# A change to a kernel

A Trainium2 kernel in raw Bass for eight cores. Each change is traced through the code before it is run; then its result is given, and at the end why.

## The inputs

From the reference program:

~~~python
kernel_name = 'mk_seq_postln_d1_jaxref_2048_489fbf'
def setup_inputs(seed: int = 0):
    np.random.seed(seed)
    _w = jnp.asarray
    def _L0_attn_setup():
        import jax, jax.numpy as jnp
        import numpy as np
        B, S, H = (4, 2048, 2048)
        key = jax.random.key(seed)
        k1, k2, k3 = jax.random.split(key, 3)
        xav_qkv = float(np.sqrt(6.0 / (H + 3 * H)))
        xav_out = float(np.sqrt(6.0 / (H + H)))
        return {'hidden_states': jax.random.normal(k1, (B, S, H), dtype=jnp.float32), 'w_qkv': jax.random.uniform(k2, (3 * H, H), minval=-xav_qkv, maxval=xav_qkv, dtype=jnp.float32), 'b_qkv': jnp.zeros((3 * H,), dtype=jnp.float32), 'w_out': jax.random.uniform(k3, (H, H), minval=-xav_out, maxval=xav_out, dtype=jnp.float32), 'b_out': jnp.zeros((H,), dtype=jnp.float32)}
    _L0_attn_in = _L0_attn_setup()
    def _L0_ffn_setup():
        import jax, jax.numpy as jnp
        import numpy as np
        B, S, D, H = (8, 4096, 2048, 5120)
        def ternarize_weight(w):
            abs_mean = jnp.maximum(jnp.mean(jnp.abs(w)), 1e-05)
            thr = 0.7 * abs_mean
            one = jnp.ones((), dtype=w.dtype)
            q = jnp.where(w > thr, one, jnp.where(w < -thr, -one, jnp.zeros((), dtype=w.dtype)))
            return w + jax.lax.stop_gradient(q * abs_mean - w)
        key = jax.random.key(seed)
        k1, k2, k3 = jax.random.split(key, 3)
        x = jax.random.normal(k1, (B, S, D), dtype=jnp.float32)
        w_fc = jax.random.normal(k2, (H, D), dtype=jnp.float32) / np.sqrt(D).astype(np.float32)
        w_proj = jax.random.normal(k3, (D, H), dtype=jnp.float32) / np.sqrt(H).astype(np.float32)
        return {'x': x, 'w_fc': w_fc, 'w_proj': w_proj}
    _L0_ffn_in = _L0_ffn_setup()
    _d = {
        "L0_attn_hidden_states": _L0_attn_in["hidden_states"],
        "L0_attn_w_qkv": _L0_attn_in["w_qkv"],
        "L0_attn_b_qkv": _L0_attn_in["b_qkv"],
        "L0_attn_w_out": _L0_attn_in["w_out"],
        "L0_attn_b_out": _L0_attn_in["b_out"],
        "L0_ffn_w_fc": _L0_ffn_in["w_fc"],
        "L0_ffn_w_proj": _L0_ffn_in["w_proj"],
    }
    _x0 = _d["L0_attn_hidden_states"]
    _d["L0_attn_hidden_states"] = jax.random.normal(jax.random.fold_in(jax.random.key(seed), 1), (8, 2048, 2048), dtype=_x0.dtype)
    del _x0
    return _d
~~~

## The kernel

This version passes the check below. Parts that the changes do not touch are left out, as marked.

~~~python
import contextlib
import numpy as np
import concourse.bass as bass
import concourse.mybir as mybir
from concourse.bass_utils import run_bass_kernel_spmd
F32 = mybir.dt.float32
BF16 = mybir.dt.bfloat16
FP16 = mybir.dt.float16
FP8 = mybir.dt.float8e4
AL = mybir.AluOpType
AF = mybir.ActivationFunctionType
AX = mybir.AxisListType
KB = 1024
ENGINES = ("sync", "gpsimd", "scalar", "vector", "tensor")
ENGSEM = {"vector": "sV", "scalar": "sA", "gpsimd": "sG", "tensor": "sP"}
ORDER = (1, 6, 7, 5, 2, 3, 4)
BANK = {1: 0, 2: 0, 6: 1, 5: 1, 3: 1, 7: 2, 4: 2}
OPENS = (1, 6, 7)
SLICED = (1, 2, 4, 5, 7, 6, 3)
# ... lines 20 to 24 left out
class Prog:
    def __init__(self, nc):
        self.nc = nc
        self.queue = {e: [] for e in ENGINES}
        self.total = {}
    def op(self, eng, fn, waits=(), mark=True):
        tok = None
        waits = list(waits)
        if mark:
            sem = ENGSEM[eng]
            n = self.total.get(sem, 0)
            if eng != "tensor" and n > 1:
                waits.append((sem, n - 1))
            self.total[sem] = n + 1
            tok = (sem, n + 1)
        self.queue[eng].append((fn, [t for t in waits if t is not None],
                                (tok[0], 1) if mark else None))
        return tok
    def dma(self, eng, out, in_, sem, waits=()):
        self.total[sem] = self.total.get(sem, 0) + 16
        self.queue[eng].append((lambda e: e.dma_start(out=out, in_=in_),
                                [t for t in waits if t is not None], (sem, 16)))
        return (sem, self.total[sem])
    def finalize(self):
        nc = self.nc
        handles = {}
        with contextlib.ExitStack() as stack:
            for name in self.total:
# ... lines 53 to 71 left out
def build_core():
# ... lines 73 to 93 left out
    y1s = scratch("y1s", [2, 7, 128, 8192])
# ... lines 95 to 102 left out
    def region(name, off, size):
        assert off + size <= AREA, (name, off)
        ap = nc.alloc_sbuf_tensor_at(name, [128, size // 2], BF16, offset=base + off).ap()
        regions.append((off, size, ap))
    def at(off, n, dt, of=None):
        size = 4 if dt == F32 else 1 if dt == FP8 else 2
        for r_off, r_size, ap in regions:
            if of is not None and of != r_off:
                continue
            if r_off <= off and off + n * size <= r_off + r_size:
                part = ap[:, (off - r_off) // 2:(off - r_off + n * size) // 2]
                return part if dt == BF16 else part.bitcast(dt)
        raise AssertionError((off, n))
# ... lines 116 to 132 left out
    RM0 = 192 * KB
# ... lines 134 to 138 left out
    for k in range(2):
        region("cp%d" % k, SRCP0 + 8 * KB * k, 8 * KB)
    region("sums", SUM0, 8 * KB)
    region("stg", STG0, 16 * KB)
    region("rm", RM0, 12 * KB)
    pb = [nc.alloc_psum_tensor("pb%d" % i, [128, 512], F32).ap() for i in range(8)]
    P = Prog(nc)
    P.op("gpsimd", lambda e: e.memset(idn, 0.0))
    t_idn = P.op("gpsimd", lambda e: e.affine_select(
        out=idn, in_=idn, compare_op=AL.not_equal, fill=1.0, base=0,
        pattern=[[-1, 128]], channel_multiplier=1), waits=[("sG", P.total["sG"])])
# ... lines 150 to 161 left out
    def stage_store(i, n, outs_ins, waits, held=()):
        toks = None
        for out, in_ in outs_ins:
            toks = P.dma("gpsimd", out, in_, "dG%d" % i, waits=waits)
        for k in range(i, i + n):
            stage_free[k] = [toks] + list(held)
        return toks
    def all_stages():
        return [t for free in stage_free for t in free]
    def engines_now():
        return [(x, P.total[x]) for x in ("sV", "sA", "sG")]
    ready = {}
    done = set()
    def stored(key, tok):
        have = ready.setdefault(key, {})
        have[tok[0]] = max(have.get(tok[0], 0), tok[1])
    def when(key):
        assert key in done, key
        return list(ready[key].items())
    sums = [at(SUM0 + 2 * KB * i, 512, F32) for i in range(4)]
    sum_half = [at(SUM0 + KB * i, 256, F32) for i in range(4)]
    def stage_place(kind, width, hi_dt, key, store_aps, parts=2):
        def place(p):
            i, free = stage_take()
            raw = STG0 + 2 * KB * i
            if kind == "A":
                vh = at(raw, 1024, hi_dt).rearrange("p (a h c) -> p a h c", a=parts, h=2)[:, :, 0, :]
                vl = at(raw, 1024, BF16).rearrange("p (a h c) -> p a h c", a=parts, h=2)[:, :, 1, :]
            else:
                vh = at(raw, 2 * width, hi_dt)[:, 0:width]
                vl = at(raw, 2 * width, BF16)[:, width:2 * width]
            def commit(t):
                stored(key, stage_store(i, 1, store_aps(p, at(raw, 2 * width, BF16)), [t]))
            return vh, vl, free, commit
        return place
    def pieces(src, toks, kind, place, buf, split=False):
        (s11, s12, s21, s22), (t11, t12, t21, t22) = src, toks
# ... lines 199 to 250 left out
    def run_all(gen):
        try:
            while True:
                next(gen)
        except StopIteration as e:
            return e.value
    def to_b(dst, kt):
        def aps(p, sl):
            return [(dst[p - 1, :, kt * 1024:(kt + 1) * 1024], sl)]
        return aps
    def to_a_tokens(dst, kt):
        def aps(p, sl):
            return [(dst[:, p - 1, :, kt * 512:(kt + 1) * 512].rearrange("q p c -> p q c"),
                     sl.rearrange("p (q c) -> p q c", q=2))]
        return aps
    def to_a_rows(dst, kt):
        def aps(p, sl):
            return [(dst[:, p - 1, :, kt * 256:(kt + 1) * 256].rearrange("j p c -> p j c"),
                     sl.rearrange("p (j c) -> p j c", j=4))]
        return aps
    srcp = [at(SRCP0 + 8 * KB * i, 2048, F32) for i in range(2)] + [at(RM0 + 4 * KB, 2048, F32)]
    srcp_free = [[], []]
    srcp_pos = [0]
    class Task:
# ... lines 275 to 279 left out
        def load(self):
# ... lines 281 to 289 left out
        def start(self):
            self.load()
# ... lines 292 to 296 left out
    def task_step():
        t = tasks[0]
        if t.gen is None:
            t.start()
            if len(tasks) > 1 and tasks[1].loaded is None and (
                    tasks[1].src_wait is None or tasks[1].src_wait in done):
                if srcp_free[srcp_pos[0]] is not None:
                    tasks[1].load()
# ... lines 305 to 319 left out
    def ensure(key):
        while key not in done:
            assert tasks, key
            task_step()
    def prep_body(kind, key, store_aps):
        def body(i, tok):
            t = yield from pieces(blocks_of(i), [tok] * 4, kind,
                                  stage_place(kind, 512, BF16, key, store_aps), sums)
            return [t, (ENGSEM["scalar"], P.total["sA"])]
        return body
    def prep_task(kind, src, key, store_aps, last, eng="gpsimd"):
        return Task([key] if last else [], src, prep_body(kind, key, store_aps), load_eng=eng)
    def x_tasks():
        return [prep_task("B", xt_in[1, kt], ("x", 1), to_b(xs, kt), kt == 7) for kt in range(8)]
    def wo_tasks(ob):
        return [prep_task("B", wo_in[ob, kt], ("wo", ob), to_b(wos[ob], kt), kt == 7)
                for kt in range(8)]
    def abs_task(src, c, key):
# ... lines 338 to 343 left out
        return Task([key] if key else [], src, body)
    abs_tok = [None]
    misc_free = [[], []]
    thr_tok = [None, None]
    def tern_stats(w):
# ... lines 349 to 351 left out
        def part2():
            t1 = P.op("tensor", lambda e: e.matmul(
                pb[7][:, 0:1], ones, col(CABS + w), start=True, stop=True),
                waits=[t, t_const] + misc_free[1])
            t2 = P.op("vector", lambda e: e.tensor_scalar(
                col(CMEAN + w), pb[7][:, 0:1], INV_N, EPS, op0=AL.mult, op1=AL.max), waits=[t1])
            misc_free[1] = [t2]
            P.op("vector", lambda e: e.tensor_single_scalar(
                col(CTHR + w), col(CMEAN + w), 0.7, op=AL.mult), waits=[t2])
            t3 = P.op("vector", lambda e: e.tensor_single_scalar(
                col(CNTHR + w), col(CMEAN + w), -0.7, op=AL.mult), waits=[t2])
            thr_tok[w] = t3
            if w == 1:
                t4 = P.op("vector", lambda e: e.tensor_tensor(
                    col(CS), col(CMEAN), col(CMEAN), op=AL.mult), waits=[t2])
                t5 = P.op("vector", lambda e: e.tensor_tensor(
                    col(CS), col(CS), col(CMEAN + 1), op=AL.mult), waits=[t4])
                thr_tok[1] = t5
        later(2, part2)
    def tern_task(w, src, key, kind, dst_q, last):
        def body(i, tok):
            a, fa = stage_take()
            q = at(STG0 + 2 * KB * a, 2048, FP8)
# ... lines 375 to 379 left out
            s = at(STG0 + 2 * KB * b, 2048, FP8)
# ... lines 381 to 394 left out
            stored(key, stage_store(a, 1, [(dst_q[0], q.rearrange("p (r c) -> p r c", r=4))], [t2], [t5]))
            stored(key, stage_store(b, 1, [(dst_q[1], s.rearrange("p (r c) -> p r c", r=4))], [t5]))
            yield 6.0
            return [t2]
        return Task([key] if last else [], src, body)
    def tern_fc(quad, kg):
        d = fcs[quad][:, :, kg * 512:(kg + 1) * 512]
        return tern_task(0, wfc_in[quad, kg], ("fc", quad), "A",
                         (d[0:4].rearrange("r p c -> p r c"), d[4:8].rearrange("r p c -> p r c")),
                         kg == 3)
    def tern_pr(db, kt):
        d = prs[db][:, :, kt * 512:(kt + 1) * 512]
        return tern_task(1, wpr_in[db, kt], ("pr", db), "B",
# ... lines 408 to 411 left out
    def later(n, fn):
        deferred.append((unit_no[0] + n, fn))
# ... lines 414 to 419 left out
    rm = [at(RM0, 1024, F32), at(RM0 + 4 * KB, 1024, F32)]
    racc = at(RM0 + 8 * KB, 1024, F32)
# ... lines 422 to 426 left out
    def softmax_task(qb, kt):
        def body(i, tok):
# ... lines 429 to 438 left out
            else:
                g = P.op("gpsimd", lambda e: e.tensor_tensor(
                    racc, racc, e0[:, 0:1024], op=AL.add), waits=[t, ("sG", P.total["sG"])])
# ... lines 442 to 445 left out
            t2 = yield from pieces((c[0], c[2], c[1], c[3]), [t] * 4, "A", stage_place(
                "A", 512, FP16, ("e", qb), to_a_tokens(es[qb], kt)), sums)
            if kt == 7:
                later(3, lambda: row_sums(qb, g))
            return [t2, g, (ENGSEM["scalar"], P.total["sA"])]
        return Task([("e", qb)] if kt == 7 else [], ss[qb, kt], body, src_wait=("s", qb))
    def row_sums(qb, g):
        t = None
        for c in range(8):
            t = P.op("tensor", lambda e, c=c: e.matmul(
                pb[6][:, c:c + 1], racc[:, 128 * c:128 * (c + 1)], ones[:, 0:1],
                start=True, stop=True), waits=([g] + misc_free[0]) if c == 0 else (),
                mark=(c == 7))
        racc_free[0] = [t]
        t2 = P.op("vector", lambda e: e.reciprocal(col(RINV + 8 * qb, 8), pb[6][:, 0:8]), waits=[t])
        misc_free[0] = [t2]
        rinv_tok[qb] = t2
        done.add(("rinv", qb))
    def max_part1(qb):
        t = None
        for c in range(8):
            b = 6 + c // 4
            t = P.op("tensor", lambda e, c=c, b=b: e.transpose(
                pb[b][:, 128 * (c % 4):128 * (c % 4 + 1)], rm[qb][:, 128 * c:128 * (c + 1)], idn),
                waits=[rm_tok[qb], t_idn] + misc_free[b - 6], mark=(c % 4 == 3))
            if c % 4 == 3:
                m = P.op("vector", lambda e, b=b, c=c: e.tensor_reduce(
                    col(MCOL + 4 * (b - 6), 4), pb[b].rearrange("p (c k) -> p c k", c=4),
                    axis=AX.X, op=AL.max), waits=[t])
                misc_free[b - 6] = [m]
        for c in range(8):
            m = P.op("vector", lambda e, c=c: e.tensor_single_scalar(
                racc[:, 128 * c:128 * (c + 1)], idn, col(MCOL + c), op=AL.mult),
                waits=[m, t_idn] + racc_free[0] if c == 0 else ())
        later(2, lambda: max_part2(qb, m, t))
    def max_part2(qb, m, tp):
        toks = []
        for b in (6, 7):
            t = P.op("tensor", lambda e, b=b: e.matmul(
                pb[b], ones, racc[:, 512 * (b - 6):512 * (b - 5)], start=True, stop=True),
                waits=[m, t_const] + misc_free[b - 6])
            t2 = P.op("scalar", lambda e, b=b: e.copy(
                rm[qb][:, 512 * (b - 6):512 * (b - 5)], pb[b]), waits=[t, tp])
            misc_free[b - 6] = [t2]
            toks.append(t2)
        racc_free[0] = [t]
        mb_tok[qb] = toks
        n = sum(1 for x in tasks if x.loaded is not None)
        tasks[n:n] = [softmax_task(qb, kt) for kt in range(8)]
    bslots16 = {p: B0 + 16 * KB * i for i, p in enumerate(ORDER)}
    srce = [[at(SRCE0 + 8 * KB * g + 2 * KB * i, 512, F32) for i in range(4)] for g in range(2)]
    srce_all = [at(SRCE0 + 8 * KB * g, 2048, F32) for g in range(2)]
    srce_free = [[], []]
    bank_ok = {}
    state = [dict(), dict()]
    def cadd(p, g, tok, c, bias):
        s = state[g]
        x, y, w = pb[3 * g], pb[3 * g + 1], pb[3 * g + 2]
# ... lines 504 to 510 left out
        if p == 1:
            s["t1"] = P.op("scalar", lambda e: e.copy(c[1], x), waits=[tok] + srce_free[g])
            bank_ok[(g, 0)] = [s["t1"]]
        elif p == 6:
            s["u2"] = add3(c[2], y, b1, c[1], [tok, s["t1"]] + srce_free[g])
            bank_ok[(g, 1)] = [s["u2"]]
        elif p == 7:
            s["p7"] = tok
        elif p == 5:
            t = add3(c[3], y, b1, c[1], [tok])
            bank_ok[(g, 1)] = [t]
            s["c22"] = P.op("vector", lambda e: e.tensor_tensor(c[3], w, c[3], op=AL.add),
                            waits=[t, s["p7"]])
            bank_ok[(g, 2)] = [s["c22"]]
        elif p == 3:
            s["c12"] = add3(c[1], y, b0, c[1], [tok])
            bank_ok[(g, 1)] = [s["c12"]]
        elif p == 4:
            s["c21"] = P.op("vector", lambda e: e.tensor_tensor(c[2], w, c[2], op=AL.add),
                            waits=[tok])
            bank_ok[(g, 2)] = [s["c21"]]
    def c11_copy(g, tok, c, bias):
        s = state[g]
        if bias:
            s["c11"] = P.op("scalar", lambda e: e.activation(
                c[0], pb[3 * g], AF.Identity, bias=bias[0]), waits=[tok, t_bqkv])
        else:
            s["c11"] = P.op("scalar", lambda e: e.copy(c[0], pb[3 * g]), waits=[tok])
        bank_ok[(g, 0)] = [s["c11"]]
    def to_operand(kind, key, place, bias_of=None):
        def run(p, g, tok):
# ... lines 542 to 544 left out
            if p == 2:
                c11_copy(g, tok, c, bias)
            if p == 4:
                s = state[g]
                toks = [s["c11"], s["c12"], s["c21"], s["c22"]]
                o = (0, 1, 2, 3) if kind == "B" else (0, 2, 1, 3)
                t = run_all(pieces([c[i] for i in o], [toks[i] for i in o], kind,
                                   stage_place(kind, 512, BF16, key, place(g)), sums))
                srce_free[g] = [t, (ENGSEM["scalar"], P.total["sA"])]
        return run
    def to_scores(qb, kt_of, first):
        def run(p, g, tok):
            c = srce[g]
            cadd(p, g, tok, c, None)
            if p == 2:
                c11_copy(g, tok, c, None)
            if p == 4:
                s = state[g]
                a = srce_all[g]
                toks = [s["c11"], s["c12"], s["c21"], s["c22"]]
                t = P.dma("gpsimd", ss[qb, kt_of(g)], a, "dS%d" % g, waits=toks)
                stored(("s", qb), t)
                if first and g == 0:
                    m = P.op("vector", lambda e: e.tensor_tensor(
                        rm[qb], a[:, 0:1024], a[:, 1024:2048], op=AL.max), waits=toks + rm_guard)
                else:
                    m = P.op("vector", lambda e: e.tensor_tensor(
                        rm[qb], rm[qb], a[:, 0:1024], op=AL.max), waits=toks + [rm_tok[qb]])
# ... lines 573 to 577 left out
    yt = [[at(SRCP0 + 4 * KB * (2 * g + i), 1024, F32) for i in range(2)] for g in range(2)]
    yt_free = [[[], []], [[], []]]
    bout_t = at(SUM0 + 4 * KB, 1024, F32)
# ... lines 581 to 585 left out
    def row_scale(rt, rs, nmr):
# ... lines 587 to 591 left out
        t = P.op("vector", lambda e: e.scalar_tensor_tensor(
            col(nmr + rt), col(MV), -1.0, col(rs + rt), op0=AL.mult, op1=AL.mult), waits=[t])
# ... lines 594 to 599 left out
    def to_rows(tile_of, scale_of, c_waits, finish):
        def run(p, g, tok):
# ... lines 602 to 604 left out
            def fold(i, j, ap, t):
                y = tile_of(g, i, j)
                return P.op("vector", lambda e: e.scalar_tensor_tensor(
                    y, ap, scale_of(g, i), y, op0=AL.mult, op1=AL.add), waits=[t] + c_waits(g, i))
            if p == 2:
                t = fold(0, 0, pb[3 * g], tok)
                bank_ok[(g, 0)] = [t]
# ... lines 612 to 621 left out
    def out_step(qb, qh, ob):
        loaded = {}
        got = {}
        def begin():
            if qh == 0 and qb == 0:
                bout_tok[0] = P.dma("gpsimd", bout_t, bout_in[:, ob * 1024:(ob + 1) * 1024], "dD",
                                    waits=bout_free[0])
            for g in range(2):
                for i in range(2):
                    r0 = rows_of(qb, i, 2 * qh + g)
# ... lines 632 to 634 left out
        def begin2():
            for g in range(2):
                for i in range(2):
                    loaded[(g, i)] = P.op("vector", lambda e, g=g, i=i: e.tensor_tensor(
                        yt[g][i], yt[g][i], bout_t, op=AL.add),
                        waits=[loaded[(g, i)], bout_tok[0]])
            bout_free[0] = [loaded[(1, 1)]]
        def finish(g, i, j, t):
            jt = 2 * qh + g
            rt = qb * 8 + i * 4 + jt
            stats(rt, 2 * ob + j, yt[g][i][:, 512 * j:512 * (j + 1)], t)
            got[(g, i)] = got.get((g, i), 0) + 1
            if got[(g, i)] == 2:
                r0 = rows_of(qb, i, jt)
                t = P.dma("gpsimd", yraw[r0:r0 + 128, ob * 1024:(ob + 1) * 1024], yt[g][i],
                          "dW%d%d" % (g, i), waits=[t])
                yt_free[g][i] = [t, bn_tok[rt]]
                stored(("y", qb, qh), t)
                if ob == 1:
                    ln1_tok[rt] = row_scale(rt, RS1, NMR1)
                    if (g, i) == (1, 1):
                        done.add(("y", qb, qh))
                        later(2, lambda: add_y1t(qb, qh))
        run = to_rows(lambda g, i, j: yt[g][i][:, 512 * j:512 * (j + 1)], lambda g, i: col(RINV + qb * 8 + i * 4 + 2 * qh + g),
# ... lines 659 to 674 stand in the diff
        v = yin[i].rearrange("p (r i c) -> p r i c", r=4, i=2)
        for r in range(4):
            r0 = rows_of(sb, r // 2, 2 * qh + r % 2)
            src = yraw[r0:r0 + 128, :].rearrange("p (i c) -> p i c", i=2)[
                :, :, 128 * kt:128 * kt + 128]
            y["tok"] = P.dma("sync", v[:, r], src, "dI%d" % i,
                             waits=(yin_free[i] + when(("y", sb, qh))) if r == 0 else ())
    def y1t_norm(y):
        t = yin[y["slot"]]
        for r in range(4):
            rt = y["sb"] * 8 + (r // 2) * 4 + 2 * y["qh"] + r % 2
            y["ok"] = P.op("scalar", lambda e, r=r, rt=rt: e.activation(
                t[:, 256 * r:256 * (r + 1)], t[:, 256 * r:256 * (r + 1)], AF.Identity,
                bias=col(NMR1 + rt), scale=col(RS1 + rt)), waits=[y["tok"], ln1_tok[rt]])
    def y1t_turn(y):
        sb, qh, kt = y["sb"], y["qh"], y["kt"]
        key = ("y1", sb)
        v = yin[y["slot"]].rearrange("p (r i c) -> p r i c", r=4, i=2)
        pt = None
        for i in range(2):
            for r in range(4):
# ... lines 696 to 727 stand in the diff
                task_step()
    def to_hidden(sb, quad):
        def run(p, g, tok):
            c = srce[g]
# ... lines 732 to 742 stand in the diff
                act(1, "c12")
            elif p == 4:
                act(2, "c21")
                t = run_all(pieces([c[0], c[2], c[1], c[3]],
                                   [s["c11"], s["c21"], s["c12"], s["c22"]], "A", stage_place(
                                       "A", 512, BF16, ("h", sb),
                                       to_a_rows(hs[sb], 2 * quad + g), 4), sums))
                srce_free[g] = [t, (ENGSEM["scalar"], P.total["sA"])]
        return run
    SRCE2 = 162 * KB
    zt_off = [178 * KB + 2 * KB * k for k in range(7)] + [140 * KB]
    zt_free = [[[] for _ in range(4)] for _ in range(2)]
    a2_off = (192 * KB, 152 * KB, 120 * KB)
    B2_AT = [10 * KB * k for k in range(12)] + [142 * KB, 130 * KB]
    def ffn2_step(sb, jt):
        loaded = {}
        got = [0, 0]
        def begin():
            for i in range(2):
                r0 = rows_of(sb, i, jt)
                for k in range(4):
                    loaded[(i, k)] = P.dma("gpsimd", zt[i][k], yraw[r0:r0 + 128, 512 * k:512 * (k + 1)],
                                           "dZ%d%d" % (i, k), waits=zt_free[i][k])
        def begin2():
# ... lines 767 to 800 left out
    srce2 = [[at(SRCE2 + 8 * KB * g + 2 * KB * k, 512, F32) for k in range(4)] for g in range(2)]
    zt = [[at(zt_off[4 * i + k], 512, F32) for k in range(4)] for i in range(2)]
    b2 = {(p, d): at(B2_AT[2 * i + d], 10240, FP8) for i, p in enumerate(ORDER) for d in range(2)}
    a2 = [at(a2_off[k], 5120, BF16) for k in range(3)]
    regions[:] = main_regions
    steps = []
    def full_a(slot, g, kt, hl, dt=BF16):
        return at(slot, 4096, dt)[:, kt * 512 + hl * 256 + g * 128:kt * 512 + hl * 256 + g * 128 + 128]
    def full_b(slot, kt, hl, dt=BF16):
        return at(slot, 8192, dt)[:, kt * 1024 + hl * 512:kt * 1024 + hl * 512 + 512]
    def step(kind, akey, asrc, bkey, bsrc, run, begin=None, begin2=None, budget=0.0, y1t=0,
             ahi=BF16, bhi=BF16, after=None):
        steps.append(dict(kind=kind, akey=akey, asrc=asrc, bkey=bkey, bsrc=bsrc, run=run,
                          begin=begin, begin2=begin2, budget=budget, y1t=y1t, ahi=ahi, bhi=bhi, after=after))
    def bias_cols(quad):
        return lambda g: (bqkv[:, 4 * quad + g:4 * quad + g + 1],
                          bqkv[:, 4 * quad + 2 + g:4 * quad + 2 + g + 1])
    for qb in range(2):
        for sb in range(2):
            for qh in range(2):
                last = (sb, qh) == (1, 1)
                def after(qb=qb):
                    done.add(("s", qb))
                    later(3, lambda: max_part1(qb))
                step("full", ("k", sb), lambda p, sb=sb, qh=qh: ks[sb, qh, p - 1], ("q", qb),
                     lambda p, qb=qb: qs[qb, p - 1],
                     to_scores(qb, lambda g, sb=sb, qh=qh: sb * 4 + qh * 2 + g, (sb, qh) == (0, 0)),
                     budget=6.0, after=after if last else None)
    for ob in range(2):
        for sb in range(2):
            for qh in range(2):
                last = (sb, qh) == (1, 1)
                step("full", ("v", sb), lambda p, sb=sb, qh=qh: vs[sb, qh, p - 1], ("wo", ob),
                     lambda p, ob=ob: wos[ob, p - 1],
                     to_operand("B", ("u", ob),
                                lambda g, ob=ob, sb=sb, qh=qh: to_b(us[ob], sb * 4 + qh * 2 + g)),
                     budget=6.0, after=(lambda ob=ob: done.add(("u", ob))) if last else None)
    for ob in range(2):
        for qb in range(2):
            for qh in range(2):
                begin, begin2, run = out_step(qb, qh, ob)
                step("full", ("e", qb), lambda p, qb=qb, qh=qh: es[qb, qh, p - 1], ("u", ob),
                     lambda p, ob=ob: us[ob, p - 1], run, begin=begin, begin2=begin2,
                     budget=0.0, y1t=1.4 if ob else 0, ahi=FP16)
# ... lines 845 to 851 stand in the diff
        for jt in range(4):
            begin, begin2, run = ffn2_step(sb, jt)
            step("pr", ("h", sb), lambda p, sb=sb, jt=jt: hs[sb, jt, p - 1], ("pr", 1),
                 lambda p: None, run, begin=begin, begin2=begin2)
    n_abs = [(wfc_in[q, k], 4 * q + k) for q in range(10) for k in range(4)] + \
        [(wpr_in[d, k], 40 + 20 * d + k) for d in range(2) for k in range(20)]
    def abs_group(w):
        return [abs_task(src, c, ("abs", w) if c == 40 * w + 39 else None)
                for src, c in n_abs[40 * w:40 * w + 40]]
    def stats_task(w):
        def body(i, tok):
            tern_stats(w)
            yield 0.5
            return []
        return Task([], None, body)
    background = [(t, 7.6) for t in x_tasks()]
    background += [(t, 1.5) for t in abs_group(0)] + [(stats_task(0), 0.0)]
    background += [(t, 7.6) for t in wo_tasks(0)]
    background += [(t, 1.5) for t in abs_group(1)] + [(stats_task(1), 0.0)]
    background += [(t, 7.6) for t in wo_tasks(1)]
    background += [(tern_fc(q, k), 6.0) for q in range(10) for k in range(4)]
    groups = [(sb, quad, g) for sb in range(2) for quad in range(12) for g in range(2)]
    cell_at = [[A0 + 2 * KB * i for i in range(7)],
               [A0 + 14 * KB + 2 * KB * i for i in range(5)] + [RM0, RM0 + 2 * KB]]
    acell = [{p: at(cell_at[j][i], 1024, BF16) for i, p in enumerate(SLICED)} for j in range(2)]
# ... lines 877 to 881 left out
    def weight_gen(n, i, tok):
# ... lines 883 to 888 left out
        return pieces(src, [tok] * 4, "A", place, sum_tiles("A", src, sums[0]), split=True)
    def tokens_gen(kt, i, tok, buf, free):
        def place(p):
            slot = bslots16[p]
            def commit(t):
                bpiece[(p, kt)] = t
            return full_b(slot, kt, 0), full_b(slot, kt, 1), free, commit
        src = blocks_of(i)
        return pieces(src, [tok] * 4, "B", place, buf)
# ... lines 898 to 900 left out
    for n in range(4 * len(groups) // 2):
        spare = min(spare + (4.5 if n % 2 else 3.0), 12.0)
        mine = []
        while background and spare > 0 and n > 2:
            t, cost = background.pop(0)
            spare -= cost
            mine.append(t)
        per_unit.append(mine)
        order += [("t", t) for t in mine if t.src is not None]
        if n + 2 < 2 * len(groups):
            order.append(("w", n + 2))
    loaded_raw = []
    def raw_ahead(k):
        while len(loaded_raw) < min(k, len(order)):
            kind, x = order[len(loaded_raw)]
            src = xt_in[0, x] if kind == "x" else x.src if kind == "t" else None
            if kind == "w":
                sb, quad, g = groups[x // 2]
                src = wqkv_in[quad, g, x % 2]
            i = len(loaded_raw) % 3
            loaded_raw.append((i, P.dma("sync", srcp[i], src, "dR%d" % i, waits=raw_free[i])))
# ... lines 922 to 927 left out
    def raw_done(i, toks):
        raw_free[i] = toks
        raw_ahead(next_raw[0] + 2)
    def last_ops():
        return [("sV", P.total["sV"]), ("sA", P.total["sA"])]
    set_free = [[], []]
    raw_ahead(3)
    for kind, x in order[:10]:
        i, tok = raw_next()
        if kind == "x":
            run_all(tokens_gen(x, i, tok, srce[x % 2], set_free[x % 2]))
            set_free[x % 2] = last_ops()
        else:
            run_all(weight_gen(x, i, tok))
# ... lines 942 to 944 left out
    def load_half(src, key, p, half, tok):
        t = P.dma("sync", at(bslots16[p] + 8 * KB * half, 4096, BF16),
                  src[:, 4096 * half:4096 * (half + 1)], "d%s%d" % ("BH"[half], p),
                  waits=[tok] + when(key))
# ... lines 949 to 951 left out
    def run_pending():
        while pending:
            c, toks, kind, key, aps, end = pending.pop(0)
            o = (0, 1, 2, 3) if kind == "B" else (0, 2, 1, 3)
            src = [c[0][i] for i in o]
            t = run_all(pieces(src, [toks[i] for i in o], kind, stage_place(kind, 512, BF16, key, aps),
                               sum_tiles(kind, src, sums[1])))
            srce_free[c[1]] = [t, ("sA", P.total["sA"])]
            if end:
                done.add(key)
    for n in range(2 * len(groups)):
        unit_no[0] = n - 2 * len(groups)
        run_deferred()
        sb, quad, g = groups[n // 2]
        half = n % 2
        for p in SLICED:
            ops = []
            slot = bslots16[p]
            for k in range(4):
# ... lines 971 to 974 left out
                if k == 0:
                    w.append(cell_ok[(n, p)])
                    if half == 0:
                        w += bank_of_free.get(p, [])
                ops += [(ah, full_b(slot, kt, 0), w), (ah, full_b(slot, kt, 1), ()),
                        (al, full_b(slot, kt, 0), ())]
            for k, (lhs, rhs, w) in enumerate(ops):
                t = P.op("tensor", lambda e, lhs=lhs, rhs=rhs, p=p, go=(half == 0 and k == 0),
                         end=(half == 1 and k == 11): e.matmul(
                             pb[p - 1], lhs, rhs, start=go, stop=end, skip_group_check=True),
                         waits=w, mark=(k == 11))
            used[(n, p)] = t
        if sb == 0 and quad == 11 and g == 1:
# ... lines 988 to 993 left out
        for t in per_unit[n]:
            i, tok = raw_next() if t.src is not None else (None, None)
            free = run_all(t.body(i, tok))
# ... lines 997 to 1004 left out
        if half == 0:
            if gen:
                run_all(gen)
# ... lines 1008 to 1013 left out
        b0 = bqkv[:, 4 * quad + g:4 * quad + g + 1]
        b1 = bqkv[:, 4 * quad + 2 + g:4 * quad + 3 + g]
        def add(out, p, b, x, waits):
            if b is None:
                return P.op("vector", lambda e: e.tensor_tensor(out, pb[p - 1], x, op=AL.add),
                            waits=[u[p]] + waits)
            return P.op("vector", lambda e: e.scalar_tensor_tensor(
                out, pb[p - 1], b, x, op0=AL.add, op1=AL.add), waits=[u[p], t_bqkv] + waits)
        t1 = P.op("scalar", lambda e, c=c: e.copy(c[1], pb[0]), waits=[u[1]] + free)
# ... lines 1023 to 1025 left out
        c11 = add(c[0], 2, b0, c[1], [t1] + free)
        bank_of_free[2] = [c11]
# ... lines 1028 to 1039 left out
        if gen:
            run_all(gen)
# ... lines 1042 to 1044 left out
        kq = quad % 4
        if quad < 4:
            kind, key, aps = "B", ("q", sb), to_b(qs[sb], 2 * kq + g)
        elif quad < 8:
            kind, key, aps = "A", ("k", sb), to_a_tokens(ks[sb], 2 * kq + g)
        else:
            kind, key, aps = "A", ("v", sb), to_a_tokens(vs[sb], 2 * kq + g)
        pending.append(((c, cs), (c11, c12, c21, c22), kind, key, aps, kq == 3 and g == 1))
    run_pending()
    pe_end = ("sP", P.total["sP"])
    for g in range(2):
        for b in range(3):
            bank_ok[(g, b)] = bank_of_free[3 * g + b + 1]
    misc_free[0] = list(bank_of_free[7])
    srcp_free[:] = raw_free[:2]
    rm_guard[:] = raw_free[2] + [pe_end]
    racc_free[0] = raw_free[2] + [pe_end]
    tasks.extend(t for t, _ in background)
    late = []
    late_credit = [0.0]
    def late_loads():
        for t in late[:2]:
            i = srcp_pos[0]
            if t.loaded is None and srcp_free[i] is not None:
                srcp_pos[0] ^= 1
                t.loaded = (i, P.dma("sync", srcp[i], t.src, "dT%d" % i, waits=srcp_free[i]),
                            unit_no[0])
                srcp_free[i] = None
    def late_step():
        late_loads()
        t = late.pop(0)
        i, tok, _ = t.loaded
# ... lines 1077 to 1083 stand in the diff
        while late and us > 0 and late_credit[0] > 0 and unit_no[0] - late[0].loaded[2] >= 3:
            late_credit[0] -= 6.0
            late_step()
    units = [(i, n) for i in range(len(steps)) for n in range(7)]
    cell_free = [[used[(2 * len(groups) - 2, SLICED[-1])]] for _ in range(3)]
    cell_free += [[pe_end] for _ in range(3)]
    chunks = []
    ring = ring2 = 0
    for u, (i, n) in enumerate(units):
        s = steps[i]
        p = ORDER[n]
        if s["kind"] == "full":
            ring = (ring + ring % 2) % 6
            chunks.append((u, 0, [ring, ring + 1], A0 + 4 * KB * ring, 4096, 0, 3))
            ring = (ring + 2) % 6
        elif s["kind"] == "fc":
            chunks.append((u, 0, [ring], A0 + 4 * KB * ring, 2048, 0, 6))
            ring = (ring + 1) % 6
        else:
            k = 6 + ring2 % 3
            ring2 += 1
            chunks.append((u, 0, [k], k - 6, 5120, 0, 3))
    cell_free += [[] for _ in range(3)]
    cell_busy = [False] * 8 + [True]
    chunk_of = {}
    for x in chunks:
        chunk_of.setdefault(x[0], []).append(x)
    next_chunk = [0]
    chunk_tok = {}
    def load_chunks(u):
        while next_chunk[0] < len(chunks):
            cu, c, cells, off, n, part, look = chunks[next_chunk[0]]
            if cu > u + look or any(cell_busy[k] for k in cells):
# ... lines 1117 to 1123 left out
            src = s["asrc"](ORDER[m])
            waits = [t for k in cells for t in cell_free[k]] + when(s["akey"])
            chunk_tok[(cu, c)] = P.dma(
                "sync", a2[off] if s["kind"] == "pr" else at(off, n, FP8 if s["kind"] == "fc" else BF16),
# ... lines 1128 to 1132 left out
    b_free = {p: [used[(2 * len(groups) - 1, p)]] for p in ORDER}
    def load_b(i, p):
        s = steps[i]
        ensure_any(s["bkey"])
        b_tok[p] = [P.dma("sync", at(bslots16[p], 8192, BF16), s["bsrc"](p), "dB%d" % p,
                          waits=b_free.get(p, []) + when(s["bkey"]))]
    def load_b2(k, waits):
        p, d = ORDER[k // 2], k % 2
        b_tok[(p, d)] = [P.dma("sync", b2[(p, d)], prs[d, TERN_B[p]], "dP%d" % k,
                               waits=waits + when(("pr", d)))]
    def product(u):
        i, n = units[u]
        s = steps[i]
        p = ORDER[n]
        opens = p in OPENS
        toks = [None, None]
        parts = chunk_of[u]
        for x in parts:
            _, c, cells, off, width, part, _ = x
            for g in range(2):
# ... lines 1153 to 1160 left out
                elif s["kind"] == "fc":
                    bo = bslots16[p]
                    for kt in range(8):
                        a = at(off, 2048, FP8)[:, kt * 256 + g * 128:kt * 256 + g * 128 + 128]
                        ops += [(a, full_b(bo, kt, 0, s["bhi"])), (a, full_b(bo, kt, 1))]
                else:
                    for kt in range(20):
                        b = b2[(p, g)][:, kt * 512:(kt + 1) * 512]
                        for hl in range(2):
                            o = kt * 256 + hl * 128
                            ops.append((a2[off][:, o:o + 128], b))
                for k, (lhs, rhs) in enumerate(ops):
# ... lines 1173 to 1175 left out
                    if k == 0:
                        waits = [chunk_tok[(u, c)]]
                        if c == 0:
                            waits += b_tok[(p, g) if s["kind"] == "pr" else p]
                            waits += bank_ok.get((g, BANK[p]), [])
                    t = P.op("tensor", lambda e, lhs=lhs, rhs=rhs, bank=bank,
                             go=(first and opens), end=(end and x is parts[-1]): e.matmul(
                                 pb[bank], lhs, rhs, start=go, stop=end, skip_group_check=True),
                             waits=waits, mark=end)
                    if end:
                        toks[g] = t
            for k in cells:
                cell_free[k] = [toks[1]]
                cell_busy[k] = False
        return p, toks
    y1t_due = [0.0]
    load_chunks(0)
    for p in ORDER:
        first = bpiece[(p, 0)]
        load_half(qs[0, p - 1], ("q", 0), p, 1, used[(2 * len(groups) - 1, p)])
        b_tok[p] = [first, bpiece[(p, 7)]]
    for u in range(len(units)):
        i, n = units[u]
        s = steps[i]
        unit_no[0] = u
        run_deferred()
        if s["kind"] == "pr" and n == 0 and steps[i - 1]["kind"] == "fc":
            for g in range(2):
                srce[g] = srce2[g]
        if n == 0 and s["kind"] == "fc" and steps[i - 1]["kind"] == "full":
            for g in range(2):
                srcp_free[g] = yt_free[g][0] + yt_free[g][1]
            late.extend([tern_pr(d, k) for d in range(2) for k in range(20)])
# ... lines 1209 to 1215 stand in the diff
            assert not tasks
            now = engines_now()
# ... lines 1218 to 1231 stand in the diff
            elif n < 6:
                for k in range(14):
                    if (10 * k + 9) // 16 == n:
                        load_b2(k, [toks[1]])
        if p == 4:
            finish_begun()
        for g in range(2):
            s["run"](p, g, toks[g])
        if n == 6 and s["after"]:
            s["after"]()
        if n == 0 and s["begin"]:
            s["begin"]()
        if n == 2 and s["begin2"]:
            s["begin2"]()
        if nxt is not None and nxt["kind"] == "pr" and s["kind"] == "fc" and n == 6:
            tail = [toks[1]] + engines_now() + all_stages() + cell_free[7]
            for k in range(14):
                if (10 * k + 9) // 16 >= 6:
                    load_b2(k, tail if k >= 12 else [toks[1]])
            cell_free[8] = [toks[1]]
            cell_busy[8] = False
            for k in range(4):
                zt_free[0][k] = tail
                zt_free[1][k] = tail
            for g in range(2):
# ... lines 1257 to 1263 stand in the diff
            y1t_due[0] += s["y1t"]
            if y1t_due[0] >= 1:
                y1t_due[0] -= 1
                pump_y1t(1)
        if u + 1 < len(units):
            load_chunks(u + 1)
    finals = [("dO%d%d" % (i, k), P.total["dO%d%d" % (i, k)]) for i in range(2) for k in range(4)]
    P.op("sync", lambda e: e.nop(), waits=finals, mark=False)
    P.finalize()
    return nc
_NC_CACHE = []
def kernel(L0_attn_hidden_states, L0_attn_w_qkv, L0_attn_b_qkv, L0_attn_w_out,
           L0_attn_b_out, L0_ffn_w_fc, L0_ffn_w_proj):
    x = np.asarray(L0_attn_hidden_states, dtype=np.float32)
    wqkv = np.asarray(L0_attn_w_qkv, dtype=np.float32)
    bqkv = np.asarray(L0_attn_b_qkv, dtype=np.float32)
    wout = np.asarray(L0_attn_w_out, dtype=np.float32)
    bout = np.asarray(L0_attn_b_out, dtype=np.float32)
    wfc = np.asarray(L0_ffn_w_fc, dtype=np.float32)
    wproj = np.asarray(L0_ffn_w_proj, dtype=np.float32)
    def rows_left(w, quads):
        v = w.reshape(quads, 2, 256, 2, 4, 2, 128).transpose(0, 4, 6, 1, 3, 5, 2)
        return np.ascontiguousarray(v).reshape(quads, 4, 128, 2048)
    def rows_right(w, quads):
# ... lines 1288 to 1292 left out
    shared = dict(
# ... lines 1294 to 1300 left out
    if not _NC_CACHE:
        _NC_CACHE.append(build_core())
    nc = _NC_CACHE[0]
    in_maps = [dict(shared, x=np.ascontiguousarray(x[i]), xt=tokens(x[i])) for i in range(8)]
    res = run_bass_kernel_spmd(nc, in_maps, core_ids=list(range(8)))
    return np.stack([np.asarray(res.results[i]["out"]) for i in range(8)], axis=0)
~~~

## The check

Each version is built for the chip and then run in the instruction-level simulator with its race detector on. The run must end, and the outputs must be finite and agree with the reference within bounds. A version can fail by a data race, a semaphore race, a deadlock, NaN or inf, wrong values, a read of memory that it has not written, or a refusal by the build. The simulator fills memory that was never written with NaN and refuses most reads of bytes that still belong to an earlier tile.

## Change 1, to the kernel above

~~~diff
--- before.py
+++ after.py
@@ -659,16 +659,14 @@
                       lambda g, i: [loaded[(g, i)], rinv_tok[qb]], finish)
         return begin, begin2, run
     bout_free = [[]]
-    yin = [at(RM0 + 4 * KB * i, 1024, F32) for i in range(2)]
-    ycp = [at(RM0 + 8 * KB + 2 * KB * i, 512, F32) for i in range(2)]
-    yin_free = [[], []]
-    ycp_free = [[]]
+    yin = [at(RM0 + 4 * KB * i, 1024, F32) for i in range(3)]
+    yin_free = [[], [], []]
     y1t_queue = []
     y1t_no = [0]
-    y1t_at = {"load": None, "norm": None}
+    y1t_line = [None, None, None]
     def add_y1t(sb, qh):
         for kt in range(8):
-            y1t_queue.append(dict(sb=sb, qh=qh, kt=kt, slot=y1t_no[0] % 2))
+            y1t_queue.append(dict(sb=sb, qh=qh, kt=kt, slot=y1t_no[0] % 3))
             y1t_no[0] += 1
     def y1t_load(y):
         sb, qh, kt, i = y["sb"], y["qh"], y["kt"], y["slot"]
@@ -696,32 +694,35 @@
                 pt = P.op("tensor", lambda e, i=i, r=r: e.transpose(
                     pb[6 + i][:, 128 * r:128 * (r + 1)], v[:, r, i, :], idn),
                     waits=([y["ok"], t_idn] + misc_free[i]) if r == 0 else (), mark=(r == 3))
-            cp = P.op("scalar", lambda e, i=i: e.copy(ycp[i], pb[6 + i]),
-                      waits=[pt] + ycp_free[0])
+        c, toks = [], []
+        for i in range(2):
+            h = yin[y["slot"]][:, 512 * i:512 * (i + 1)]
+            cp = P.op("scalar", lambda e, h=h, i=i: e.copy(h, pb[6 + i]), waits=[pt])
             misc_free[i] = [cp]
-        yin_free[y["slot"]] = [pt]
-        c = [ycp[0][:, 0:256], ycp[0][:, 256:512], ycp[1][:, 0:256], ycp[1][:, 256:512]]
+            c += [h[:, 0:256], h[:, 256:512]]
+            toks += [cp, cp]
         def aps(p, sl):
             d = y1s[sb, p - 1, :, kt * 1024:(kt + 1) * 1024].rearrange("p (h c) -> p h c", h=2)
             return [(d[:, :, 256 * qh:256 * qh + 256], sl.rearrange("p (h c) -> p h c", h=2))]
-        x = run_all(pieces(c, [cp] * 4, "B", stage_place("B", 256, FP16, key, aps), sum_half))
-        ycp_free[0] = [x, (ENGSEM["scalar"], P.total["sA"])]
+        x = run_all(pieces(c, toks, "B", stage_place("B", 256, FP16, key, aps), sum_half))
+        yin_free[y["slot"]] = [x, (ENGSEM["scalar"], P.total["sA"])]
         if qh == 1 and kt == 7:
             done.add(key)
     def pump_y1t(n):
         for _ in range(n):
-            if y1t_at["norm"]:
-                y1t_turn(y1t_at["norm"])
-            y1t_at["norm"] = None
+            if y1t_line[2]:
+                y1t_turn(y1t_line[2])
             nxt = y1t_queue.pop(0) if y1t_queue else None
             if nxt:
                 y1t_load(nxt)
-            if y1t_at["load"]:
-                y1t_norm(y1t_at["load"])
-            y1t_at["norm"], y1t_at["load"] = y1t_at["load"], nxt
+            if y1t_line[1]:
+                y1t_norm(y1t_line[1])
+            y1t_line[:] = [nxt, y1t_line[0], y1t_line[1]]
+    def y1t_left():
+        return bool(y1t_queue) or any(y1t_line)
     def ensure_any(key):
         while key not in done:
-            if y1t_queue or y1t_at["load"] or y1t_at["norm"]:
+            if y1t_left():
                 pump_y1t(1)
             else:
                 assert tasks, key
@@ -732,11 +733,12 @@
             s = state[g]
             cadd(p, g, tok, c, None)
             def act(i, name):
-                s[name] = P.op("vector", lambda e: e.scalar_tensor_tensor(
-                    c[i], c[i], 0.0, c[i], op0=AL.max, op1=AL.mult), waits=[s[name]])
+                t = P.op("scalar", lambda e: e.activation(c[i], c[i], AF.Relu), waits=[s[name]])
+                s[name] = P.op("scalar", lambda e: e.activation(c[i], c[i], AF.Square), waits=[t])
             if p == 2:
-                c11_copy(g, tok, c, None)
-                act(0, "c11")
+                t = P.op("scalar", lambda e: e.activation(c[0], pb[3 * g], AF.Relu), waits=[tok])
+                bank_ok[(g, 0)] = [t]
+                s["c11"] = P.op("scalar", lambda e: e.activation(c[0], c[0], AF.Square), waits=[t])
             elif p == 5:
                 act(3, "c22")
             elif p == 3:
@@ -845,7 +847,7 @@
     for sb in range(2):
         for quad in range(10):
             step("fc", ("fc", quad), lambda p, quad=quad: fcs[quad, TERN_A[p]], ("y1", sb),
-                 lambda p, sb=sb: y1s[sb, p - 1], to_hidden(sb, quad), budget=2.4, y1t=0.5 if sb == 0 else 0,
+                 lambda p, sb=sb: y1s[sb, p - 1], to_hidden(sb, quad), budget=2.6, y1t=0.5 if sb == 0 else 0,
                  bhi=FP16,
                  after=(lambda sb=sb: done.add(("h", sb))) if quad == 9 else None)
     for sb in range(2):
@@ -1077,7 +1079,6 @@
         srcp_free[i] = run_all(t.body(i, tok))
         for k in t.keys:
             done.add(k)
-        late_loads()
     def late_pump(us):
         late_loads()
         late_credit[0] = min(late_credit[0] + us, 12.0)
@@ -1209,7 +1210,7 @@
         if n == 0 and s["kind"] == "fc" and steps[i + 1]["kind"] == "pr":
             while late:
                 late_step()
-            cell_free[6] = yin_free[0] + yin_free[1] + ycp_free[0]
+            cell_free[6] = yin_free[0] + yin_free[1] + yin_free[2]
             cell_free[7] = srcp_free[0] + srcp_free[1]
         load_chunks(u)
         if n == 0 and s["akey"][0] == "e" and steps[i - 1]["akey"][0] == "v":
@@ -1218,14 +1219,13 @@
             bout_free[0] = now
             for g in range(2):
                 yt_free[g] = [now, now]
-            yin_free[:] = [now, now]
-            ycp_free[0] = now
+            yin_free[:] = [now, now, now]
         p, toks = product(u)
         b_free[p] = [toks[1]]
         nxt = steps[i + 1] if i + 1 < len(steps) else None
         if nxt is not None and nxt["bkey"] != s["bkey"]:
             if nxt["kind"] == "fc" and s["kind"] == "full":
-                for q in ORDER[:4] if n == 3 else ORDER[n:n + 1] if n > 3 else ():
+                for q in ORDER[:6] if n == 5 else ORDER[n:n + 1] if n > 5 else ():
                     load_b(i + 1, q)
             elif nxt["kind"] != "pr":
                 load_b(i + 1, p)
@@ -1257,7 +1257,7 @@
                 srce_free[g] = tail
         if s["kind"] == "fc":
             changing = s["bkey"] != steps[i + 1]["bkey"] or (s["bkey"] != steps[i - 1]["bkey"] and n < 4)
-            late_pump(0.0 if changing else s["budget"])
+            late_pump(0.0 if changing or y1t_left() else s["budget"])
         elif s["kind"] == "full":
             pump(s["budget"])
         if s["kind"] != "pr":
~~~

### Trace

1. The hunks, in order.
- H1: `yin` grows from two to three 4 KB slots at RM0; `ycp` and `ycp_free` go; slot is `% 3`; the pipeline `y1t_line` has three places.
- H2: `y1t_turn` copies `pb[6+i]` back into the tile's own `yin` slot; tokens are per half; `yin_free` takes `[x, sA]`; `pump_y1t` gains a stage; `y1t_left` is new.
- H3: in `to_hidden`, relu-square moves from VectorE to two ScalarE activations; `c11` reads `pb[3g]` directly.
- H4: `budget` 2.4 becomes 2.6.
- H5: the trailing `late_loads()` leaves `late_step`.
- H6: `cell_free[6]` takes three `yin_free` lists.
- H7: `yin_free` reset for three slots; `load_b` for the first fc step moves from n==3 to n==5.
- H8: `late_pump` gets 0.0 while `y1t_left()`.

2. H1, space. Slot 2 spans RM0+8 KB to RM0+12 KB, and `region("rm", RM0, 12 * KB)` holds it exactly. Those bytes were `ycp` and, earlier, `racc`. Is the first load of slot 2 ordered after the `racc` users? `yin_free[:] = [now, now, now]` covers sV, sA and sG. The TensorE reads in `row_sums` are waited on by the reciprocal `t2`, a VectorE op. The first y1t load also waits `when(("y", sb, qh))`, stores that follow folds waiting on `rinv_tok[qb]`. For qb=1, the ob=0 steps already folded with `rinv_tok[1]`, earlier on VectorE. Closed.

3. H2, the pipeline by hand. Tiles T0, T1, T2, T3 take slots 0, 1, 2, 0.
- Pump 1: load T0; line [T0, None, None].
- Pump 2: load T1; `y1t_line[1]` is None; line [T1, T0, None].
- Pump 3: load T2; norm T0; line [T2, T1, T0].
- Pump 4: turn T0, load T3 into slot 0, norm T1.

The turn precedes the load, so `yin_free[0]` is fresh when T3 reads it. With an empty queue the line still shifts, so Tk-3 has always turned when Tk loads. The last tile T31 (slot 1) turns three pumps after its load. `any(y1t_line)` keeps `ensure_any` pumping until then, since the dicts are non-empty.

4. H2, semaphores `dI%d`. Slot 2 uses the new name `dI2`. Four DMAs add 64 per tile, and `y["tok"]` is the last total. Can a later tile's increments fill that count? T3's first DMA waits `yin_free[0]`, which follows T0's norm, which waited on 64. No overlap.

5. H2, the in-place copy. Half i=0 overwrites columns 0 to 511, rows r=0 and r=1 of `v` for both i. The transposes for i=1 read those bytes. Does the copy precede them? The `cp` loop now stands after both transpose loops, so `pt` is the i=1, r=3 transpose. The lambda binds `h` and `i`, and `waits=[pt]` is evaluated at the call. The Trainium skill, "TensorE: Matmul & The Clock Gate", states that matmuls start and end in program order and that a transpose is a matmul. So `pt` covers all eight reads, and also the writes to bank 6. The norm writes precede through `y["ok"]`; that wait is unchanged.

6. H2, banks and readers. `misc_free[i] = [cp]` guards the next transposes into `pb[6+i]`. Blocks `c[0..1]` wait on cp0 and `c[2..3]` on cp1, each matching its writer, and the layout equals the old `ycp` layout. The release `[x, sA]` is the form `ycp_free` had. It follows `pt` through the copies, so the wait dropped with `yin_free = [pt]` is still implied. The body of `pieces` is left out.

7. H3, values and legality. Relu then Square gives max(x,0)², equal to max(x,0)·x. ScalarE reads PSUM and writes fp32 SBUF, both allowed. The Trainium skill, "ScalarE: Activation LUTs", lists Relu and Square, gives both a budget of 1 ULP, and warns that a function missing from the active set gives wrong values, which the compiler back end normally prevents by placing table loads. Each second op waits `[t]`, so the same-engine read-after-write has its semaphore.

8. H3, hazards in ORDER 1, 6, 7, 5, 2, 3, 4.
- p=5: `act(3)` waits `c22`; `c[3]` is not touched again before `pieces`.
- p=2: the Relu writes `c[0]` waiting only `[tok]`. Is `c[0]` free? `t1` at p=1 is a ScalarE op that waited `srce_free[g]`. `P.op` adds `(sem, n - 1)`, a wait on the op two back. After t1(g0) and t1(g1) come the four `act(3)` ops, so both t1 are complete before the Relu starts.
- `bank_ok[(g, 0)] = [t]` names the op that reads bank 3g. Another engine on that bank at the same time? `cadd` has no p==2 branch.
- p=3: VectorE writes `c[1]`, then `act(1)` rewrites it on ScalarE. Earlier VectorE readers of `c[1]` are `u2` and the p=5 add. `c12` comes at least two VectorE ops after both, so the `n - 1` wait completes them. `act` waits `c12`.
- p=4: `act(2)` waits `c21`.
- `bank_ok` is set in `cadd` before `act` rebinds `s[name]`, so it still names the VectorE reader.

The dropped `bias` path was unused, as `None` was passed.

9. H5 and the forced drain. `late_step` still opens with `late_loads()`, and so does `late_pump`. Could `late[0].loaded` be None in the pump's while test? After A pops, B is loaded at the same call. Trip 2 calls `late_loads`, where B is loaded and C takes A's freed slot. B pops and `late[0]` is C, loaded. With one task left, `late[:2]` loads it likewise. No None is subscripted.

10. H7, build order of `load_b`. In the last full step (qb=1, qh=1, ob=1), `load_b` calls `ensure_any(("y1", 0))`. The tiles of (0,0) and (0,1) were queued in earlier steps through `later(2, ...)`, so the key can be reached. At n=5 `ORDER[:6]` loads six slots, and `b_free` of each was set at its own unit, p=3 just above. At n=6 p=4 is loaded. All seven load, as before. For sb=1, `ensure_any(("y1", 1))` runs at step quad 9, n=0, after (1,1) was queued.

11. Deadlock. Every wait names a token already issued in build order, and each queue follows build order. The y1t loads on sync wait on ScalarE and VectorE ops issued earlier. No cycle forms.

12. H8, H4, H6. `late_pump(0.0)` still loads, adds no credit, and the remaining tasks drain in `while late`. Does `cell_free[7] = srcp_free[0] + srcp_free[1]` meet a None? After the drain each loaded slot has been run and reset to a list. `a2[0]` at 192 KB, 10 KB long, overlaps slots 0 and 1 and half of slot 2, and `cell_free[6]` includes all three. All tiles had turned by then, because ("y1", 1) is done at T31's turn. Whether `tern_task` uses any other RM bytes is in lines left out; for the late tasks the printed lines use `srcp[0..1]` and stages only.

13. Weighing. No step reached a fault. The riskiest new access is the in-place `e.copy(h, pb[6 + i])` into bytes the transposes read, closed by `waits=[pt]` with `pt` the last transpose. Next is the reuse of a slot, closed by `yin_free[y["slot"]] = [x, ...]`. The residual risk lies in the unprinted `pieces` and `finalize`, and would most likely show as a race. The forecast is a pass.

Verdict before the run: it passes the check (chance of passing: 80 in 100).

### Result

The version passed the check. It also gave the right result on a Trainium2 chip.

## Why change 1 passed

A near version failed with a data race:

~~~text
PsumBankConflict: PSUM bank conflict (core 0): DVE READ(pb6) and the earlier Activation READ(pb6) both use PSUM bank 6, partitions 0-31, and nothing orders them: the earlier instruction is Activation instruction #1690 and engine DVE is only synchronized with Activation instructions through #1689.
Prior Instruction I-11267 : ACT Activation out=[dt.float16@stg_56_set:[[8192, 128], [1, 256]]] in=[dt.float32@pb6_set:[[512, 128], [1, 256]], 0, 1, 0] func=ActivationFunctionType.Copy  update:S[sA]++1
[cut]
~~~

From that version to this one:

~~~diff
--- before.py
+++ after.py
@@ -695,14 +695,16 @@
                     pb[6 + i][:, 128 * r:128 * (r + 1)], v[:, r, i, :], idn),
                     waits=([y["ok"], t_idn] + misc_free[i]) if r == 0 else (), mark=(r == 3))
-        c01 = yin[y["slot"]][:, 0:256]
-        cp = P.op("scalar", lambda e: e.copy(c01, pb[6][:, 256:512]), waits=[pt])
-        c = [pb[6][:, 0:256], c01, pb[7][:, 0:256], pb[7][:, 256:512]]
+        c, toks = [], []
+        for i in range(2):
+            h = yin[y["slot"]][:, 512 * i:512 * (i + 1)]
+            cp = P.op("scalar", lambda e, h=h, i=i: e.copy(h, pb[6 + i]), waits=[pt])
+            misc_free[i] = [cp]
+            c += [h[:, 0:256], h[:, 256:512]]
+            toks += [cp, cp]
         def aps(p, sl):
             d = y1s[sb, p - 1, :, kt * 1024:(kt + 1) * 1024].rearrange("p (h c) -> p h c", h=2)
             return [(d[:, :, 256 * qh:256 * qh + 256], sl.rearrange("p (h c) -> p h c", h=2))]
-        x = run_all(pieces(c, [pt, cp, pt, pt], "B", stage_place("B", 256, FP16, key, aps), sum_half))
-        for i in range(2):
-            misc_free[i] = [x, (ENGSEM["scalar"], P.total["sA"])]
-        yin_free[y["slot"]] = [x]
+        x = run_all(pieces(c, toks, "B", stage_place("B", 256, FP16, key, aps), sum_half))
+        yin_free[y["slot"]] = [x, (ENGSEM["scalar"], P.total["sA"])]
         if qh == 1 and kt == 7:
             done.add(key)
~~~

The most exposed place is the hand-over of the transposed tile in `y1t_turn`, once `ycp` is gone. The kernel empties each bank with one ScalarE op, `e.copy(h, pb[6 + i])` with `waits=[pt]`, and gives `pieces` only SBUF views: `c += [h[:, 0:256], h[:, 256:512]]`, `toks += [cp, cp]`. The copy overwrites bytes the transposes read. `pt` is the last transpose, and the Trainium skill ("TensorE: Matmul & The Clock Gate") states that matmuls finish in program order. `misc_free[i] = [cp]` holds back the next transposes.

The near version passed PSUM directly: `c = [pb[6][:, 0:256], c01, pb[7][:, 0:256], pb[7][:, 256:512]]`, with `pt` as token for three blocks. `pt` orders a reader after the transposes, not after the other engine's read that waits on the same `pt`. The message shows a ScalarE Copy, I-11267, reading 256 columns of `pb6` into `stg`, and a DVE read of `pb6` synchronised only through Activation #1689 of #1690. Both likely come from `pieces`, whose body is left out.

The rule stands in the message and in the Trainium skill ("PSUM — Partial Sum Buffer"): two engines on one bank and quadrant collide, read against read included. In the passing version one engine reads each bank inside `y1t_turn`; the kernel before the change was protected the same way by its copy into `ycp`.

The trace in hindsight. Steps 5 and 6 decided it: one ScalarE copy per bank behind `pt`, with readers tied to `cp`. The trace never noted that feeding `pieces` from SBUF keeps two engines off banks 6 and 7.

Step 12's "reset to a list" holds: the `while late` drain runs each loaded task, and `srcp_free[i] = run_all(t.body(i, tok))` stores the list `[t2]` that the body returns.

Steps 6, 8 and 12 rested on left-out lines: `pieces`, the head of `cadd` ("no p==2 branch") and `tern_task`. The run settles those doubts for this schedule.

To carry over. When a change removes a staging buffer between PSUM and a helper that spreads work over ScalarE and VectorE, check what the helper is handed: SBUF views behind a single copy per bank are safe, while PSUM views let two engines read one bank with only the TensorE token between them.
